# A change to a kernel

A Trainium2 kernel in raw Bass. Each change is traced through the code before it is run; then its result is given, and at the end why.

## The inputs

From the reference program:

~~~python
kernel_name = 'mk_vit_tower_cls_d2_tok_img256_r4_d49b25'
~~~

The reference program's inputs, by name, type and shape:

~~~text
x: float32 [32, 3, 64, 64]
cls_tok: float32 [1, 1, 64]
L0_tok_W: float32 [64, 768]
L0_tok_b: float32 [64]
L0_attn_W_qk: float32 [2, 64, 64]
L0_attn_b_qk: float32 [2, 64]
L0_attn_W_v: float32 [64, 64]
L0_attn_b_v: float32 [64]
L0_attn_gamma: float32 [64]
L0_attn_beta: float32 [64]
L0_ffn_W_fx: float32 [64, 512]
L0_ffn_b_fx: float32 [512]
L0_ffn_W_x: float32 [64, 512]
L0_ffn_b_x: float32 [512]
L0_ffn_W_slice: float32 [64, 64]
L0_ffn_b_slice: float32 [64]
L0_ffn_W_q: float32 [64, 64]
L0_ffn_W_k: float32 [64, 64]
L0_ffn_W_v: float32 [64, 64]
L0_ffn_W_out: float32 [512, 64]
L0_ffn_b_out: float32 [64]
L0_ffn_temperature: float32 [1, 8, 1, 1]
L1_attn_Wq: float32 [64, 64]
L1_attn_Wk: float32 [64, 64]
L1_attn_Wv: float32 [64, 64]
L1_attn_Wo: float32 [64, 64]
L1_ffn_gate_w: float32 [64, 16]
L1_ffn_gate_b: float32 [16]
L1_ffn_w1: float32 [16, 64, 128]
L1_ffn_w2: float32 [16, 64, 128]
L1_ffn_w3: float32 [16, 128, 64]
~~~

## The kernel

This version passes the check below. Parts that the changes do not touch are left out, as marked.

~~~python
from contextlib import ExitStack
import concourse.bass as bass
from concourse import mybir
F32 = mybir.dt.float32
F32R = mybir.dt.float32r
ALU = mybir.AluOpType
ACT = mybir.ActivationFunctionType
AX_X = mybir.AxisListType.X
EPS = 1e-5
def vit_tower_kernel(nc, x, cls_tok, tok_W, tok_b, a0_W_qk, a0_b_qk, a0_W_v, a0_b_v, a0_gamma, a0_beta,
                     f0_W_fx, f0_b_fx, f0_W_x, f0_b_x, f0_W_slice, f0_b_slice, f0_W_q, f0_W_k, f0_W_v,
                     f0_W_out, f0_b_out, f0_temperature, a1_Wq, a1_Wk, a1_Wv, a1_Wo,
                     f1_gate_w, f1_gate_b, f1_w1, f1_w2, f1_w3, out):
    B, C, IMG, _ = x.shape
    D = cls_tok.shape[2]
    PATCH = 16
    HP = IMG // PATCH
    N = HP * HP + 1
    G = 6
    R = G * N
    NT = -(-B // G)
    TP = NT * R
    T = B * N
    H = f0_temperature.shape[1]
    HH = H // 2
    S = f0_W_slice.shape[1]
    E, _, HID = f1_w1.shape
    A = D + 1
# ... lines 29 to 34 left out
    LOW = 32
# ... lines 36 to 38 left out
    with ExitStack() as ctx:
# ... lines 40 to 43 left out
        bank = [ctx.enter_context(nc.psum_tensor(f"bank{i}", [128, 512], F32)) for i in range(8)]
# ... lines 45 to 52 left out
        tokb = sb("tokb", [D, 1])
        cls = sb("cls", [D, 1])
        wk_a = sb("wk_a", [A, D])
        wq_a = sb("wq_a", [A, D])
        wv_a = sb("wv_a", [A, D])
        gamma = sb("gamma", [D, 1])
        beta = sb("beta", [D, 1])
        wfx_a = sb("wfx_a", [A, H * D])
        wx_a = sb("wx_a", [A, H * D])
        wslice = sb("wslice", [128, S])
        bslice = sb("bslice", [D + 1, S])
        wq2 = sb("wq2", [128, D])
        wk2 = sb("wk2", [128, D])
        wv2 = sb("wv2", [D, 2, D])
        wout = sb("wout", [128, HH, D])
        bout = sb("bout", [D, 1])
        temp = sb("temp", [128, H])
        l1q = sb("l1q", [D, D])
        l1k = sb("l1k", [D, D])
        l1v = sb("l1v", [D, D])
        l1o = sb("l1o", [D, D])
        gate_a = sb("gate_a", [A, E])
        w3 = sb("w3", [HID, E, D])
        ident = sb("ident", [128, 128])
        EPSC = sb("eps_col", [128, 1])
        imgmask = sb("imgmask", [R, G])
        same = sb("same", [R, R])
        causal = sb("causal", [R, R])
        fold = sb("fold", [A, D])
        pickb = sb("pickb", [A, 2 * D])
        ONE = sb("one_col", [128, 1])
        rev = sb("rev", [R, E])
        pick = sb("pick", [LOW + E, E], F32R)
        tokwT = sb("tokwT", [128, NCH, D])
        wfxT = sb("wfxT", [128, HH, 2, D])
        wxT = sb("wxT", [128, HH, 2, D])
        wvT = sb("wvT", [128, D])
        rtemp = sb("rtemp", [128, H])
        ws = sb("ws", [128, H, S])
        wsh, wsl = (sb(n, [128, H, S], F32R) for n in ("wsh", "wsl"))
        qT = sb("qT", [128, HH, 2, D])
        kT = sb("kT", [128, HH, 2, D])
        gramh, graml = (sb(n, [128, H, 2 * D], F32R) for n in ("gramh", "graml"))
        wvo = sb("wvo", [128, HH, D])
        voh, vol = (sb(n, [128, H, D], F32R) for n in ("voh", "vol"))
        g1 = sb("g1", [D, D])
        l1oT = sb("l1oT", [D, D])
        vo1 = sb("vo1", [D, D])
        hT0 = sb("hT0", [D, TP])
# ... lines 102 to 110 left out
        xT = sb("xT", [A, TP])
# ... lines 112 to 115 left out
        smT = sb("smT", [D, TP])
        q0T = sb("q0T", [D, TP])
        qsT = sb("qsT", [D, TP])
# ... lines 119 to 142 left out
        etx = sb("etx", [128, 3, H, R])
# ... lines 144 to 156 left out
        with ExitStack() as early:
            xre = early.enter_context(nc.sbuf_tensor("xre", [128, 2, CH], F32))
            kexp = early.enter_context(nc.sbuf_tensor("kexp", [D, T], F32))
            sm = early.enter_context(nc.sbuf_tensor("sm", [R, NT, D], F32))
            vexp = early.enter_context(nc.sbuf_tensor("vexp", [R, 2, G, D], F32))
        fe = sb("fe", [128, 2, G // 2, H, S])
        with ExitStack() as early:
            t1h, t1l = (early.enter_context(nc.sbuf_tensor(n, [2 * D, H, T], F32R)) for n in ("t1h", "t1l"))
# ... lines 165 to 173 stand in the diff
            t1_ps t1_hi t1_lo s_ps s_max s_sub s_exp s_sum s_rec s_w n_sum n_eps n_rec s_n m_ps m_sb z_ps z_sb sn_ps snT_sb
            l_ps u_max u_sub u_exp u_sum u_rec u_w et_ps et_sb r_ps r_sb p_ps p_sb vo_ps2 vo_sb2 o_ps o_sb ot_ps
            t_ps t_sb
# ... lines 177 to 184 stand in the diff
            sp.dma_start(tokw[:, :], tok_W).then_inc(s["tokw_in"], 16)
# ... lines 186 to 192 stand in the diff
                sp.dma_start(w2[half, :, :], f1_w2.rearrange("e d f -> d e f")).then_inc(s["w12_in"], 16)
            sp.wait_ge(s["e_res"], 1)
            ov = out.rearrange("b n d -> (b n) d")
            full = NT - 1
# ... lines 197 to 206 stand in the diff
            if k >= 2:
                engine.wait_ge(s["pix_ps"], k - 1)
            v = xin[:, c, :].rearrange("p (i w j) -> p w i j", i=PATCH, w=HP)
            copy(xre[:, k % 2, :].rearrange("p (w i j) -> p w i j", w=HP, i=IH),
# ... lines 211 to 253 stand in the diff
                if k >= 2:
                    act.wait_ge(s["tok_ps"], k - 1)
                evac(pixT[:, 0, :], bank[0][:, :]).then_inc(s["pix_even"], 1)
            act.wait_ge(s["tok_ps"], NCH)
            for j in range(HP):
                nc.scalar.activation(
                    hT0[:, 0:T].rearrange("p (b n) -> p b n", n=N)[:, :, 1 + j::HP],
                    bank[2][0:D, j * B * HP:(j + 1) * B * HP].rearrange("p (b a) -> p b a", a=HP),
                    ACT.Identity, bias=tokb[:, 0:1]).then_inc(s["tok_sb"], 1)
            loads = [0]
# ... lines 264 to 279 stand in the diff
            act.wait_ge(s["v_ps"], 1)
# ... lines 281 to 298 stand in the diff
                    act.wait_ge(s["s_w"], t - 1)
                nc.scalar.activation(sexp[0:rows[t], t % 2], sexp[0:rows[t], t % 2], ACT.Exp).then_inc(s["s_exp"], 1)
            def blocks(t):
# ... lines 302 to 305 left out
                for i in range(2):
                    for j in range(2):
                        src, dst = (slice(a * S, (a + 1) * S) for a in (i, j))
                        def view(a):
                            return a.rearrange("p k (q i n) -> p k q i n", q=G // 2, i=2)[:, :, 0:np_, j, :]
                        evac(view(etx[dst, t % 3, i::2, :]),
                             view(bank[4][src, 0:HH * R].rearrange("p (k r) -> p k r", k=HH))).then_inc(s["et_sb"], 1)
            def spread_z(t):
# ... lines 314 to 316 left out
                for i in range(imgs[t]):
                    nc.scalar.activation(zx[0:rows[t], t % 2, i, :], bank[7][0:rows[t], :], ACT.Copy,
                                         scale=imgmask[0:rows[t], i:i + 1]).then_inc(s["z_sb"], 1)
# ... lines 320 to 372 left out
            evac(vt1[:, :, :], bank[4][0:R, 0:NT * D].rearrange("p (t d) -> p t d", t=NT)).then_inc(s["v_sb"], 1)
            layernorm(3)
            evac(xS[0:D, 0:FIRST], bank[6][0:D, 0:FIRST]).then_inc(s["x_hi"], 1)
# ... lines 376 to 379 left out
            evac(dispT[0:E, 0:FIRST], bank[4][0:E, 0:FIRST]).then_inc(s["d_sb"], 1)
            evac(dispT[0:E, FIRST:TP], bank[5][0:E, 0:TP - FIRST]).then_inc(s["d_sb"], 1)
            for n in range(2 * E):
# ... lines 383 to 386 left out
            act.wait_ge(s["e_out"], 2 * E)
            for i in range(2):
# ... lines 389 to 443 stand in the diff
                    pool.wait_ge(s["lam_ps"], t - 1)
                nc.gpsimd.tensor_tensor(vexp[:, 0], v0[:, t:t + 1, :].to_broadcast([R, G, D]),
                                        imgmask[:, :].unsqueeze(2).to_broadcast([R, G, D]), ALU.mult).then_inc(s["vexp_p"], 1)
            def weights(t):
# ... lines 448 to 450 left out
                rt = rows[t]
                nc.gpsimd.tensor_tensor(sw[0:rt, t % 2], sexp[0:rt, t % 2],
                                        srec[0:rt, t, :].unsqueeze(2).to_broadcast([rt, H, S]), ALU.mult).then_inc(s["s_w"], 1)
            def scaled(t):
                for p in range(pairs[t]):
                    pool.wait_ge(s["u_rec"], sum(pairs[0:t]) + p + 1)
                    nc.gpsimd.tensor_tensor(fe[:, t % 2, p], fe[:, t % 2, p],
                                            urec[:, t % 2, p, :].unsqueeze(2).to_broadcast([128, H, S]), ALU.mult).then_inc(s["u_w"], 1)
# ... lines 459 to 464 left out
            pool.wait_ge(s["w12_in"], 4 * 16)
            for wi, hi in ((w1, w1h), (w2, w2h)):
                nc.gpsimd.tensor_copy(hi[:, :, :], wi[:, :, :]).then_inc(s["w_hi"], 1)
            for j, (wi, hi, lo) in enumerate(((w1, w1h, w1l), (w2, w2h, w2l))):
                pool.wait_ge(s["w_hi"], j + 1)
                nc.gpsimd.tensor_tensor(lo[:, :, :], wi[:, :, :], hi[:, :, :].bitcast(F32), ALU.subtract).then_inc(s["w_lo"], 1)
        @block.vector
# ... lines 472 to 500 stand in the diff
            for k in range(1, NCH, 2):
                reorder(k, dve, cp, s["re_odd"])
# ... lines 503 to 505 left out
                cp(pixT[:, 1, :], bank[1][:, :]).then_inc(s["pix_odd"], 1)
            dve.wait_ge(s["small_in"], 5 * 16)
            cp(hT0[:, 0:T].rearrange("p (b n) -> p b n", n=N)[:, :, 0:1],
# ... lines 509 to 515 stand in the diff
                nc.vector.scalar_tensor_tensor(out=xc[:, :, :], in0=musum[:, :].unsqueeze(2).to_broadcast([R, NT, D]),
                                               scalar=-1.0 / D, in1=h[:, :, :], op0=ALU.mult, op1=ALU.add).then_inc(s["ln_cen"], 1)
                dve.wait_ge(s["ln_sq"], k + 1)
                nc.vector.tensor_reduce(vsum[:, :], sq[:, :, :], AX_X, ALU.add).then_inc(s["ln_var"], 1)
                dve.wait_ge(s["ln_std"], k + 1)
                nc.vector.reciprocal(rstd[:, :], std[:, :]).then_inc(s["ln_rstd"], 1)
# ... lines 522 to 527 stand in the diff
            for i in range(2):
                dve.wait_ge(s["k_ps"], i + 1)
                nc.vector.tensor_reduce(kmax[:, i * XC:(i + 1) * XC], bank[i][0:D, 0:HALF].rearrange("p (b n) -> p b n", n=N),
                                        AX_X, ALU.max).then_inc(s["k_max"], 1)
                dve.wait_ge(s["k_max"], i + 1)
                nc.vector.tensor_tensor(kexp[:, i * HALF:(i + 1) * HALF].rearrange("p (b n) -> p b n", n=N),
                                        bank[i][0:D, 0:HALF].rearrange("p (b n) -> p b n", n=N),
                                        kmax[:, i * XC:(i + 1) * XC].unsqueeze(2).to_broadcast([D, XC, N]),
                                        ALU.subtract).then_inc(s["k_sub"], 1)
            dve.wait_ge(s["k_exp"], 1)
            kv = kexp[:, :].rearrange("p (b n) -> p b n", n=N)
            nc.vector.tensor_reduce(ksum[:, :], kv, AX_X, ALU.add).then_inc(s["k_sum"], 1)
            dve.wait_ge(s["k_sum"], 1)
            nc.vector.reciprocal(krec[:, :], ksum[:, :]).then_inc(s["k_rec"], 1)
            dve.wait_ge(s["k_rec"], 1)
            nc.vector.tensor_tensor(smT[:, 0:T].rearrange("p (b n) -> p b n", n=N), kv,
                                    krec[:, :].unsqueeze(2).to_broadcast([D, B, N]), ALU.mult).then_inc(s["k_sm"], 1)
# ... lines 545 to 566 left out
            def split_tokens(j, feats):
# ... lines 568 to 570 left out
                nc.vector.tensor_tensor(xS[D:D + feats, FIRST:TP], bank[7][0:feats, 0:TP - FIRST],
                                        xS[0:feats, FIRST:TP].bitcast(F32), ALU.subtract).then_inc(s["x_lo"], 1)
                dve.wait_ge(s["x_hi"], j + 1)
                nc.vector.tensor_tensor(xS[D:D + feats, 0:FIRST], bank[6][0:feats, 0:FIRST],
                                        xS[0:feats, 0:FIRST].bitcast(F32), ALU.subtract).then_inc(s["x_lo"], 1)
            def mask_attention(k, op_scalar):
                dve.wait_ge(s["at_ps"], k + 1)
                for b_, t0, t1_ in ((0, 0, NT - 1), (1, NT - 1, NT)):
                    src = bank[b_][0:R, 0:(t1_ - t0) * R].rearrange("p (t r) -> p t r", r=R)
                    m = (same if k == 0 else causal)[:, :].unsqueeze(1).to_broadcast([R, t1_ - t0, R])
                    if k == 0:
                        i_ = nc.vector.tensor_tensor(att[:, t0:t1_, :], src, m, ALU.mult)
                    else:
                        i_ = nc.vector.scalar_tensor_tensor(out=att[:, t0:t1_, :], in0=src, scalar=0.0, in1=m,
                                                            op0=ALU.max, op1=ALU.mult)
                    i_.then_inc(s["at_sb"], 1)
# ... lines 587 to 596 stand in the diff
                dve.wait_ge(s["t1_hi"], n + 1)
                nc.vector.tensor_tensor(t1l[:, hd, i * HALF:(i + 1) * HALF], bank[3 + n % 4][:, 0:HALF],
                                        t1h[:, hd, i * HALF:(i + 1) * HALF].bitcast(F32), ALU.subtract).then_inc(s["t1_lo"], 1)
            def slice_softmax(t):
                rt = rows[t]
                ps = bank[0][0:rt, :].rearrange("p (h g) -> p h g", h=H)
                dve.wait_ge(s["s_ps"], t + 1)
                nc.vector.tensor_reduce(smax[0:rt, t, :], ps, AX_X, ALU.max).then_inc(s["s_max"], 1)
# ... lines 605 to 607 left out
                nc.vector.tensor_tensor(sexp[0:rt, t % 2], ps, smax[0:rt, t, :].unsqueeze(2).to_broadcast([rt, H, S]),
                                        ALU.subtract).then_inc(s["s_sub"], 1)
            def slice_sum(t):
                rt = rows[t]
# ... lines 612 to 615 left out
            def norms(t):
                rt, im = rows[t], imgs[t]
                ps = bank[4][:, 0:HH * R].rearrange("p (k i n) -> p k i n", k=HH, i=G)[:, :, 0:im, :]
# ... lines 619 to 629 left out
            def mask_pairs(ps_sem, dst, heads_of, sb_sem, t, used):
                rt = rows[t]
# ... lines 632 to 639 left out
            def slice_attention_softmax(t, p):
                if 0 <= t < NT and p < pairs[t]:
                    u = sum(pairs[0:t]) + p
                    ps = bank[5 + u % 2][:, :].rearrange("p (h g) -> p h g", h=H)
# ... lines 644 to 657 left out
            for i in range(NT + 3):
# ... lines 659 to 673 left out
                if i >= 3:
                    mask_pairs(s["p_ps"], pT, (slice(0, H, 2), slice(1, H, 2)), s["p_sb"], i - 3, s["o_ps"])
# ... lines 676 to 678 left out
                if i < NT:
                    mask_pairs(s["m_ps"], mm, (slice(0, HH), slice(HH, H)), s["m_sb"], i, s["z_ps"])
# ... lines 681 to 686 stand in the diff
            layernorm(3)
            split_tokens(1, D)
            steps = [0]
            def step(ins):
                steps[0] += 1
                ins.then_inc(s["g_step"], 1)
# ... lines 693 to 699 left out
            nc.vector.tensor_tensor(gd[:, :, :], gps, over(gmax), ALU.subtract).then_inc(s["g_sub"], 1)
# ... lines 701 to 718 left out
            nc.vector.tensor_tensor(dispT[LOW:LOW + E, FIRST:TP], bank[5][0:E, 0:TP - FIRST], dispT[0:E, FIRST:TP].bitcast(F32), ALU.subtract).then_inc(s["d_lo"], 1)
            for n in range(2 * E):
                dve.wait_ge(s["e_silu"], n + 1)
                dve.wait_ge(s["e2_ps"], n + 1)
                nc.vector.tensor_tensor(hid[:, n % 2, :], silu[:, n % 2, :], bank[2 + n % 2][:, 0:HALF], ALU.mult).then_inc(s["e_hid"], 1)
# ... lines 724 to 727 left out
                nc.vector.tensor_tensor(hidw[:, n % 2, :], hid[:, n % 2, :], bank[4 + n % 2][:, 0:HALF], ALU.mult).then_inc(s["e_w"], 1)
            dve.wait_ge(s["e_fin"], 1)
            nc.vector.tensor_tensor(xn[:, :, :], h[:, :, :], bank[0][0:R, 0:NT * D].rearrange("p (t d) -> p t d", t=NT),
                                    ALU.add).then_inc(s["e_res"], 1)
        @block.tensor
        def _(pe):
            def mm_(o, l, r, start=True, stop=True):
# ... lines 735 to 783 stand in the diff
                if k < NCH:
                    pe.wait_ge(s["re_odd"] if k % 2 else s["re_even"], k // 2 + 1)
                    if k >= 2:
                        pe.wait_ge(pixels(k - 2), (k - 2) // 2 + 1)
                    for w in range(HP):
                        last = tr(bank[k % 2][:, w * 128:(w + 1) * 128], xre[:, k % 2, w * 128:(w + 1) * 128], 128)
                    last.then_inc(s["pix_ps"], 1)
                if k >= 1:
# ... lines 792 to 798 stand in the diff
            def layernorm(k):
                pe.wait_ge(s["ln_xn"], k + 1)
                for t in range(NT):
                    b_, c0 = (6, t * R) if t < NT - 1 else (7, 0)
# ... lines 803 to 810 stand in the diff
                last = mm_(bank[4][0:R, t * D:(t + 1) * D], xT[:, t * R:(t + 1) * R], wv_a[:, :])
# ... lines 812 to 819 stand in the diff
            pe.wait_ge(s["sm_sb"], 1)
            pe.wait_ge(s["q_sb"], 2)
            for t in range(NT):
# ... lines 823 to 825 left out
                    pe.wait_ge(s["vexp_p"], t // 2 + 1)
                if t >= 4:
# ... lines 828 to 833 stand in the diff
                for t in range(NT):
                    b_, c0 = (0, t * R) if t < NT - 1 else (1, 0)
                    last = mm_(bank[b_][0:R, c0:c0 + R], left[0:D, t * R:(t + 1) * R], right[0:D, t * R:(t + 1) * R])
                last.then_inc(s["at_ps"], 1)
                pe.wait_ge(s["at_sb"], 2 * (k + 1))
            attention(smT, qsT, 0)
            for t in range(NT):
                mm_(bank[5][0:R, t * D:(t + 1) * D], att[:, t, :], v0[:, t, :], True, False)
# ... lines 842 to 848 stand in the diff
                for n in range(2 * H):
                    i, hd = divmod(n, H)
                    if n >= 4:
                        pe.wait_ge(s["t1_lo"], n - 3)
                    cols = slice(i * HALF, (i + 1) * HALF)
                    mm_(bank[3 + n % 4][:, 0:HALF], gramh[:, hd, :], xS[:, cols], True, False)
                    mm_(bank[3 + n % 4][:, 0:HALF], graml[:, hd, :], xS[:, cols], False, True).then_inc(s["t1_ps"], 1)
# ... lines 856 to 861 stand in the diff
                if t >= 1:
                    pe.wait_ge(s["s_sub"], t)
                if t >= 4:
                    pe.wait_ge(s["vo_sb2"], t - 3)
                mm_(bank[0][0:rows[t], :], xS[:, slots(t)], flat(wsh), True, False)
                mm_(bank[0][0:rows[t], :], xS[:, slots(t)], flat(wsl), False, True).then_inc(s["s_ps"], 1)
            def weights_T(t):
                rt = rows[t]
# ... lines 870 to 877 left out
            def token_products(t):
                rt = rows[t]
# ... lines 880 to 888 left out
            def z(t):
                rt = rows[t]
# ... lines 891 to 897 left out
            def slices(t):
                rt = rows[t]
# ... lines 900 to 905 left out
            def logits(t, p):
                if 0 <= t < NT and p < pairs[t]:
                    rt = rows[t]
# ... lines 909 to 935 left out
            def products_back(t):
                rt = rows[t]
# ... lines 938 to 943 left out
            def output(t):
                rt = rows[t]
# ... lines 946 to 992 left out
            for t in range(NT):
                last = mm_(bank[3][0:R, t * E:(t + 1) * E], xT[:, t * R:(t + 1) * R], gate_a[:, :])
            last.then_inc(s["g_ps"], 1)
            pe.wait_ge(s["moe_in"], 16)
            pe.wait_ge(s["g_disp"], 1)
            for t in range(NT):
# ... lines 999 to 1005 stand in the diff
                e, i = divmod(n, 2)
                pe.wait_ge(s["e_w"], n + 1)
                mm_(bank[6 + i][0:D, 0:HALF], w3[:, e, :], hidw[:, n % 2, :], e == 0, e == E - 1).then_inc(s["e_out"], 1)
            for n in range(2 * E):
                e, i = divmod(n, 2)
                cols = slice(i * HALF, (i + 1) * HALF)
# ... lines 1012 to 1054 left out
~~~

## The check

Each version is built for the chip and then run in the instruction-level simulator with its race detector on. The run must end, and the outputs must be finite and agree with the reference within bounds. A version can fail by a data race, a semaphore race, a deadlock, NaN or inf, wrong values, a read of memory that it has not written, or a refusal by the build. The simulator fills memory that was never written with NaN and refuses most reads of bytes that still belong to an earlier tile.

## Change 1, to the kernel above

~~~diff
--- before.py
+++ after.py
@@ -165,9 +165,9 @@
         with ExitStack() as early:
             w1, w2 = (early.enter_context(nc.sbuf_tensor(n, [2 * D, E, HID], F32)) for n in ("w1", "w2"))
         w1l, w2l, w1h, w2h = (sb(n, [2 * D, E, HID], F32R) for n in ("w1l", "w2l", "w1h", "w2h"))
-        names = """x_in0 x_in1 x_in2 tokw_in a0_in f0_in l1_in moe_in w12_in small_in const
+        names = """x_in0 x_in1 x_in2 tokw_in a0_in f0_in l1_in moe_in w12_in small_in fx_in ident const late
             tokwT_ps tokwT_sb re_even re_odd pix_ps pix_even pix_odd tok_ps tok_sb htm_ps h_upd
-            wT_ps wT_sb ab_ps ab_sb gram_ps gram_hi gram_sb ws_ps ws_sb ws_hi ws_lo rt wvo_ps wvo_sb vo_ps vo_hi vo_sb l1_ps l1_sb l1b_ps l1b_sb
+            wT_ps wT_sb ab_ps ab_sb pick gram_ps gram_hi gram_sb ws_ps ws_sb ws_hi ws_lo rt wvo_ps wvo_sb vo_ps vo_hi vo_sb l1_ps l1_sb l1b_ps l1b_sb
             ln_sum ln_cen ln_sq ln_var ln_std ln_rstd ln_xn ln_ps ln_xT
             k_ps q_ps v_ps k_max k_sub k_exp k_sum k_rec k_sm q_sb v_sb sm_ps sm_sb vexp_d vexp_p lam_ps bn_st bn_mv bn_std
             bn_rstd bn_a bn_m bn_c q_scaled at_ps at_sb ao_ps
@@ -177,8 +177,13 @@
             w_hi w_lo x_pad x_hi x_hi_last x_lo g_ps g_max g_sub g_exp g_step g_disp d_zero d_ps d_sb d_lo e1_ps e2_ps db_ps e_silu e_hid e_w e_out e_outT e_fin
             e_res stored""".split()
         s = {n: sem(n) for n in names}
-        CONSTS = 25 + N + E
+        CONSTS = 20
+        LATE = 3 + N + E
         block = ctx.enter_context(nc.Block())
+        def row(v):
+            return v.rearrange("(a n) -> a n", a=1)
+        def col(v):
+            return v.rearrange("(n a) -> n a", a=1)
         @block.sync
         def _(sp):
             xv = x.rearrange("b c (hp i) w -> c b hp (i w)", hp=HP)
@@ -186,7 +191,25 @@
             for c in range(C):
                 for b0 in range(0, B, B // 4):
                     sp.dma_start(xin[b0 * HP:(b0 + B // 4) * HP, c, :], xv[c, b0:b0 + B // 4]).then_inc(s[f"x_in{c}"], 16)
-            sp.dma_start(w3[:, :, :], f1_w3.rearrange("e f d -> f e d")).then_inc(s["moe_in"], 16)
+            for group, loads in (
+                    ("small_in", ((tokb[:, :], col(tok_b)), (cls[:, :], col(cls_tok.rearrange("a b d -> (a b d)"))),
+                                  (bout[:, :], col(f0_b_out)), (gamma[:, :], col(a0_gamma)), (beta[:, :], col(a0_beta)))),
+                    ("fx_in", ((wfx_a[0:D, :], f0_W_fx), (wfx_a[D:A, :], row(f0_b_fx)),
+                               (wx_a[0:D, :], f0_W_x), (wx_a[D:A, :], row(f0_b_x)),
+                               (wv2[:, 0, :], f0_W_v), (wv2[:, 1, :], f0_W_v))),
+                    ("a0_in", ((wk_a[0:D, :], a0_W_qk[1]), (wk_a[D:A, :], a0_b_qk[1:2, :]),
+                               (wq_a[0:D, :], a0_W_qk[0]), (wq_a[D:A, :], a0_b_qk[0:1, :]),
+                               (wv_a[0:D, :], a0_W_v), (wv_a[D:A, :], row(a0_b_v)))),
+                    ("f0_in", ((wq2[0:D, :], f0_W_q), (wq2[D:128, :], f0_W_q), (wk2[0:D, :], f0_W_k), (wk2[D:128, :], f0_W_k),
+                               (wout[:, :, :], f0_W_out.rearrange("(a p) d -> p a d", p=128)),
+                               (wslice[0:D, :], f0_W_slice), (wslice[D:128, :], f0_W_slice),
+                               (bslice[0:1, :], row(f0_b_slice)), (bslice[D:D + 1, :], row(f0_b_slice)),
+                               (temp[:, :], f0_temperature.rearrange("a h b c -> a (h b c)").to_broadcast([128, H])))),
+                    ("l1_in", ((l1q[:, :], a1_Wq), (l1k[:, :], a1_Wk), (l1v[:, :], a1_Wv), (l1o[:, :], a1_Wo),
+                               (gate_a[0:D, :], f1_gate_w), (gate_a[D:A, :], row(f1_gate_b)))),
+                    ("moe_in", ((w3[:, :, :], f1_w3.rearrange("e f d -> f e d")),))):
+                for dst, src in loads:
+                    sp.dma_start(dst, src).then_inc(s[group], 16)
             sp.wait_ge(s["m_ps"], NT)
             for half in (slice(0, D), slice(D, 2 * D)):
                 sp.dma_start(w1[half, :, :], f1_w1.rearrange("e d f -> d e f")).then_inc(s["w12_in"], 16)
@@ -197,10 +220,6 @@
             sp.dma_start(ov[0:full * R, :].rearrange("(t p) d -> p t d", p=R), xn[:, 0:full, :]).then_inc(s["stored"], 16)
             sp.dma_start(ov[full * R:T, :], xn[0:rows[full], full, :]).then_inc(s["stored"], 16)
             sp.wait_ge(s["stored"], 32)
-        def row(v, n=1):
-            return v.rearrange("(a n) -> a n", a=n)
-        def col(v):
-            return v.rearrange("(n a) -> n a", a=1)
         def reorder(k, engine, copy, done):
             c, ih = divmod(k, PATCH // IH)
             engine.wait_ge(s[f"x_in{c}"], 4 * 16)
@@ -211,43 +230,10 @@
                  v[:, :, ih * IH:(ih + 1) * IH, :]).then_inc(done, 1)
         @block.scalar
         def _(act):
-            for dst, src in ((wfx_a[0:D, :], f0_W_fx), (wfx_a[D:A, :], row(f0_b_fx)),
-                             (wx_a[0:D, :], f0_W_x), (wx_a[D:A, :], row(f0_b_x)),
-                             (wslice[0:D, :], f0_W_slice), (wslice[D:128, :], f0_W_slice), (bslice[0:1, :], row(f0_b_slice)), (bslice[D:D + 1, :], row(f0_b_slice)),
-                             (wq2[0:D, :], f0_W_q), (wq2[D:128, :], f0_W_q), (wk2[0:D, :], f0_W_k), (wk2[D:128, :], f0_W_k),
-                             (wv2[:, 0, :], f0_W_v), (wv2[:, 1, :], f0_W_v),
-                             (wout[:, :, :], f0_W_out.rearrange("(a p) d -> p a d", p=128)),
-                             (temp[:, :], f0_temperature.rearrange("a h b c -> a (h b c)").to_broadcast([128, H]))):
-                act.dma_start(dst, src).then_inc(s["f0_in"], 16)
             def evac(dst, src):
                 return nc.scalar.activation(dst, src, ACT.Copy)
             act.wait_ge(s["tokwT_ps"], 1)
             evac(tokwT[:, :, :], bank[0][:, 0:NCH * D].rearrange("p (k d) -> p k d", k=NCH)).then_inc(s["tokwT_sb"], 1)
-            def twice(ps):
-                return ps[:, 0:HH * D].rearrange("p (k d) -> p k d", k=HH).unsqueeze(2).to_broadcast([128, HH, 2, D])
-            act.wait_ge(s["wT_ps"], 1)
-            evac(wfxT[:, :, :, :], twice(bank[1])).then_inc(s["wT_sb"], 1)
-            act.wait_ge(s["wT_ps"], 2)
-            evac(wxT[:, :, :, :], twice(bank[2])).then_inc(s["wT_sb"], 1)
-            act.wait_ge(s["wT_ps"], 3)
-            evac(wvT[:, :], bank[3][:, 0:D]).then_inc(s["wT_sb"], 1)
-            act.wait_ge(s["ab_ps"], 1)
-            nc.scalar.activation(qT[:, :, :, :], twice(bank[4]), ACT.Copy, scale=float(D) ** -0.5).then_inc(s["ab_sb"], 1)
-            act.wait_ge(s["ab_ps"], 2)
-            evac(kT[:, :, :, :], twice(bank[5])).then_inc(s["ab_sb"], 1)
-            act.wait_ge(s["wvo_ps"], 1)
-            evac(wvo[:, :, :], bank[6][:, 0:HH * D].rearrange("p (k d) -> p k d", k=HH)).then_inc(s["wvo_sb"], 1)
-            act.wait_ge(s["gram_ps"], 1)
-            for i in range(2):
-                evac(gramh[:, i::2, :], bank[i][:, :].rearrange("p (k d) -> p k d", k=HH)).then_inc(s["gram_hi"], 1)
-            act.wait_ge(s["vo_ps"], 1)
-            for i in range(2):
-                evac(voh[:, i::2, :], bank[6 + i][:, 0:HH * D].rearrange("p (k d) -> p k d", k=HH)).then_inc(s["vo_hi"], 1)
-            act.wait_ge(s["l1_ps"], 1)
-            evac(g1[:, :], bank[4][0:D, 0:D]).then_inc(s["l1_sb"], 1)
-            evac(l1oT[:, :], bank[4][0:D, D:2 * D]).then_inc(s["l1_sb"], 1)
-            act.wait_ge(s["l1b_ps"], 1)
-            evac(vo1[:, :], bank[5][0:D, 0:D]).then_inc(s["l1b_sb"], 1)
             for k in range(0, NCH, 2):
                 reorder(k, act, evac, s["re_even"])
                 act.wait_ge(s["pix_ps"], k + 1)
@@ -264,16 +250,40 @@
             def tables(function):
                 nc.scalar.activation(spare[:, loads[0]:loads[0] + 1], EPSC[0:1, 0:1], function)
                 loads[0] += 1
-            def layernorm(k):
+            def layernorm(k, while_waiting=lambda: None):
                 tables(ACT.Sqrt)
                 act.wait_ge(s["ln_cen"], k + 1)
                 nc.scalar.activation(sq[:, :, :], xc[:, :, :], ACT.Square).then_inc(s["ln_sq"], 1)
                 act.wait_ge(s["ln_var"], k + 1)
                 nc.scalar.activation(std[:, :], vsum[:, :], ACT.Sqrt, bias=EPSC[0:R, 0:1], scale=1.0 / D).then_inc(s["ln_std"], 1)
                 tables(ACT.Exp)
+                while_waiting()
                 act.wait_ge(s["ln_ps"], k + 1)
                 evac(xT[0:D, 0:FIRST], bank[6][0:D, 0:FIRST]).then_inc(s["ln_xT"], 1)
-            layernorm(0)
+            def twice(ps):
+                return ps[:, 0:HH * D].rearrange("p (k d) -> p k d", k=HH).unsqueeze(2).to_broadcast([128, HH, 2, D])
+            def folded_first():
+                act.wait_ge(s["wT_ps"], 1)
+                evac(wfxT[:, :, :, :], twice(bank[0])).then_inc(s["wT_sb"], 1)
+                act.wait_ge(s["wT_ps"], 2)
+                evac(wxT[:, :, :, :], twice(bank[1])).then_inc(s["wT_sb"], 1)
+                act.wait_ge(s["wT_ps"], 3)
+                evac(wvT[:, :], bank[2][:, 0:D]).then_inc(s["wT_sb"], 1)
+            def folded_second():
+                act.wait_ge(s["ab_ps"], 1)
+                nc.scalar.activation(qT[:, :, :, :], twice(bank[6]), ACT.Copy, scale=float(D) ** -0.5).then_inc(s["ab_sb"], 1)
+                act.wait_ge(s["ab_ps"], 2)
+                evac(kT[:, :, :, :], twice(bank[7])).then_inc(s["ab_sb"], 1)
+                act.wait_ge(s["wvo_ps"], 1)
+                evac(wvo[:, :, :], bank[5][:, 0:HH * D].rearrange("p (k d) -> p k d", k=HH)).then_inc(s["wvo_sb"], 1)
+            def folded_third():
+                act.wait_ge(s["gram_ps"], 1)
+                for i in range(2):
+                    evac(gramh[:, i::2, :], bank[i][:, :].rearrange("p (k d) -> p k d", k=HH)).then_inc(s["gram_hi"], 1)
+                act.wait_ge(s["vo_ps"], 1)
+                for i in range(2):
+                    evac(voh[:, i::2, :], bank[2 + i][:, 0:HH * D].rearrange("p (k d) -> p k d", k=HH)).then_inc(s["vo_hi"], 1)
+            layernorm(0, folded_first)
             for i in range(2):
                 act.wait_ge(s["q_ps"], i + 1)
                 evac(q0T[:, i * HALF:(i + 1) * HALF], bank[2 + i][0:D, 0:HALF]).then_inc(s["q_sb"], 1)
@@ -281,18 +291,24 @@
             evac(v0[:, :, :], bank[4][0:R, 0:NT * D].rearrange("p (t d) -> p t d", t=NT)).then_inc(s["v_sb"], 1)
             act.wait_ge(s["k_sub"], 2)
             nc.scalar.activation(kexp[:, :], kexp[:, :], ACT.Exp).then_inc(s["k_exp"], 1)
+            folded_second()
             act.wait_ge(s["sm_ps"], 1)
             evac(sm[:, :, :], bank[5][0:R, 0:NT * D].rearrange("p (t d) -> p t d", t=NT)).then_inc(s["sm_sb"], 1)
             tables(ACT.Sqrt)
             act.wait_ge(s["bn_mv"], 1)
             nc.scalar.activation(bnl[:, :], mv[:, 1:2], ACT.Sqrt, bias=EPSC[0:D, 0:1]).then_inc(s["bn_std"], 1)
-            layernorm(1)
+            layernorm(1, folded_third)
             act.wait_ge(s["x_pad"], 2)
             evac(xS[0:D - 1, 0:FIRST], bank[6][0:D - 1, 0:FIRST]).then_inc(s["x_hi"], 1)
             def product_parts(n):
                 i, hd = divmod(n, H)
                 act.wait_ge(s["t1_ps"], n + 1)
                 evac(t1h[:, hd, i * HALF:(i + 1) * HALF], bank[3 + n % 4][:, 0:HALF]).then_inc(s["t1_hi"], 1)
+            act.wait_ge(s["l1_ps"], 1)
+            evac(g1[:, :], bank[4][0:D, 0:D]).then_inc(s["l1_sb"], 1)
+            evac(l1oT[:, :], bank[4][0:D, D:2 * D]).then_inc(s["l1_sb"], 1)
+            act.wait_ge(s["l1b_ps"], 1)
+            evac(vo1[:, :], bank[5][0:D, 0:D]).then_inc(s["l1b_sb"], 1)
             def slice_exp(t):
                 act.wait_ge(s["s_sub"], t + 1)
                 if t >= 2:
@@ -389,55 +405,47 @@
                 evac(hT0[:, i * HALF:(i + 1) * HALF], bank[6 + i][0:D, 0:HALF]).then_inc(s["e_outT"], 1)
         @block.gpsimd
         def _(pool):
-            for dst, src in ((tokb[:, :], col(tok_b)), (cls[:, :], col(cls_tok.rearrange("a b d -> (a b d)"))),
-                             (bout[:, :], col(f0_b_out)), (gamma[:, :], col(a0_gamma)), (beta[:, :], col(a0_beta))):
-                pool.dma_start(dst, src).then_inc(s["small_in"], 16)
-            for dst, src in ((wk_a[0:D, :], a0_W_qk[1]), (wk_a[D:A, :], a0_b_qk[1:2, :]),
-                             (wq_a[0:D, :], a0_W_qk[0]), (wq_a[D:A, :], a0_b_qk[0:1, :]),
-                             (wv_a[0:D, :], a0_W_v), (wv_a[D:A, :], row(a0_b_v))):
-                pool.dma_start(dst, src).then_inc(s["a0_in"], 16)
-            for dst, src in ((l1q[:, :], a1_Wq), (l1k[:, :], a1_Wk), (l1v[:, :], a1_Wv), (l1o[:, :], a1_Wo),
-                             (gate_a[0:D, :], f1_gate_w), (gate_a[D:A, :], row(f1_gate_b))):
-                pool.dma_start(dst, src).then_inc(s["l1_in"], 16)
-            made = [0]
-            def link(ins):
-                made[0] += 1
-                ins.then_inc(s["const"], 1)
-                pool.wait_ge(s["const"], made[0])
-            def select(t, pattern, base, mult, op, fill):
+            made = {"ident": 0, "const": 0, "late": 0}
+            def link(ins, what):
+                made[what] += 1
+                ins.then_inc(s[what], 1)
+                pool.wait_ge(s[what], made[what])
+            def fill(t, value, what="const"):
+                link(nc.gpsimd.memset(t, value), what)
+            def select(t, pattern, base, mult, op, value, what="const"):
                 link(nc.gpsimd.affine_select(out=t, in_=t, pattern=pattern, base=base, channel_multiplier=mult,
-                                             compare_op=op, fill=fill))
-            link(nc.gpsimd.memset(ident[:, :], 0.0))
-            select(ident[:, :], [[-1, 128]], 0, 1, ALU.not_equal, 1.0)
-            link(nc.gpsimd.memset(xT[D:A, :], 1.0))
-            link(nc.gpsimd.memset(hT0[:, T:TP], 0.0))
-            link(nc.gpsimd.memset(pickb[:, :], 0.0))
-            link(nc.gpsimd.memset(pickb[:, D - 1::D], 1.0))
-            link(nc.gpsimd.memset(ONE[:, :], 1.0))
-            link(nc.gpsimd.memset(fold[:, :], 0.0))
+                                             compare_op=op, fill=value), what)
+            fill(ident[:, :], 0.0, "ident")
+            select(ident[:, :], [[-1, 128]], 0, 1, ALU.not_equal, 1.0, "ident")
+            fill(fold[:, :], 0.0)
             select(fold[:, :], [[-1, D]], 0, 1, ALU.not_equal, 1.0)
             select(fold[:, :], [[0, D]], 1 - D, 1, ALU.not_equal, -1.0)
-            link(nc.gpsimd.memset(fold[:, D - 1:D], 0.0))
-            link(nc.gpsimd.memset(fold[D:A, D - 1:D], 1.0))
-            link(nc.gpsimd.memset(smT[:, T:TP], 0.0))
-            link(nc.gpsimd.memset(q0T[:, T:TP], 0.0))
-            link(nc.gpsimd.memset(qsT[:, T:TP], 0.0))
-            link(nc.gpsimd.memset(EPSC[:, :], EPS))
-            link(nc.gpsimd.memset(imgmask[:, :], 1.0))
+            fill(fold[:, D - 1:D], 0.0)
+            fill(fold[D:A, D - 1:D], 1.0)
+            fill(pickb[:, :], 0.0)
+            fill(pickb[:, D - 1::D], 1.0)
+            fill(ONE[:, :], 1.0)
+            fill(EPSC[:, :], EPS)
+            fill(xT[D:A, :], 1.0)
+            for pad in (hT0, smT, q0T, qsT):
+                fill(pad[:, T:TP], 0.0)
+            fill(imgmask[:, :], 1.0)
             select(imgmask[:, :], [[-N, G]], 0, 1, ALU.is_ge, 0.0)
             select(imgmask[:, :], [[N, G]], N - 1, -1, ALU.is_ge, 0.0)
             same3 = same[:, :].rearrange("p (i n) -> p i n", i=G)
-            link(nc.gpsimd.memset(same[:, :], 1.0))
+            fill(same[:, :], 1.0)
             select(same3, [[-N, G], [0, N]], 0, 1, ALU.is_ge, 0.0)
             select(same3, [[N, G], [0, N]], N - 1, -1, ALU.is_ge, 0.0)
+            assert made["const"] == CONSTS
+            fill(etx[:, :, :, :], 0.0, "late")
             causal3 = causal[:, :].rearrange("p (i n) -> p i n", i=G)
             for l in range(N):
-                link(nc.gpsimd.memset(causal3[:, :, l:l + 1], 1.0 / max(l, 1)))
-            select(causal3, [[-N, G], [0, N]], 0, 1, ALU.is_ge, 0.0)
-            select(causal3, [[N, G], [1, N]], 0, -1, ALU.is_ge, 0.0)
+                fill(causal3[:, :, l:l + 1], 1.0 / max(l, 1), "late")
+            select(causal3, [[-N, G], [0, N]], 0, 1, ALU.is_ge, 0.0, "late")
+            select(causal3, [[N, G], [1, N]], 0, -1, ALU.is_ge, 0.0, "late")
             for e in range(E):
-                link(nc.gpsimd.memset(rev[:, e:e + 1], float(E - e)))
-            link(nc.gpsimd.memset(etx[:, :, :, :], 0.0))
+                fill(rev[:, e:e + 1], float(E - e), "late")
+            assert made["late"] == LATE
             for t in range(0, NT, 2):
                 pool.wait_ge(s["v_sb"], 1)
                 if t >= 2:
@@ -472,29 +480,9 @@
         def _(dve):
             def cp(dst, src):
                 return nc.vector.tensor_copy(dst, src)
-            dve.wait_ge(s["f0_in"], 16 * 16)
-            nc.vector.tensor_scalar(rtemp[:, :], temp[:, :], 0.1, 5.0, ALU.max, ALU.min).then_inc(s["rt"], 1)
-            dve.wait_ge(s["rt"], 1)
-            nc.vector.reciprocal(rtemp[:, :], rtemp[:, :]).then_inc(s["rt"], 1)
-            dve.wait_ge(s["rt"], 2)
-            dve.wait_ge(s["ws_ps"], 1)
-            for i in range(2):
-                nc.vector.tensor_tensor(ws[:, i::2, :], bank[2 + 5 * i][:, 0:HH * S].rearrange("p (k g) -> p k g", k=HH),
-                                        rtemp[:, i::2].unsqueeze(2).to_broadcast([128, HH, S]), ALU.mult).then_inc(s["ws_sb"], 1)
-            dve.wait_ge(s["ws_sb"], 2)
-            cp(wsh[:, :, :], ws[:, :, :]).then_inc(s["ws_hi"], 1)
-            dve.wait_ge(s["ws_hi"], 1)
-            nc.vector.tensor_tensor(wsl[:, :, :], ws[:, :, :], wsh[:, :, :].bitcast(F32), ALU.subtract).then_inc(s["ws_lo"], 1)
-            for i in range(2):
-                dve.wait_ge(s["gram_hi"], i + 1)
-                nc.vector.tensor_tensor(graml[:, i::2, :], bank[i][:, :].rearrange("p (k d) -> p k d", k=HH),
-                                        gramh[:, i::2, :].bitcast(F32), ALU.subtract).then_inc(s["gram_sb"], 1)
-            for i in range(2):
-                dve.wait_ge(s["vo_hi"], i + 1)
-                nc.vector.tensor_tensor(vol[:, i::2, :], bank[6 + i][:, 0:HH * D].rearrange("p (k d) -> p k d", k=HH),
-                                        voh[:, i::2, :].bitcast(F32), ALU.subtract).then_inc(s["vo_sb"], 1)
             dve.wait_ge(s["const"], CONSTS)
-            nc.vector.tensor_tensor(pick[:, :], ident[0:LOW + E, 0:E], ident[0:LOW + E, LOW:LOW + E], ALU.add).then_inc(s["rt"], 1)
+            dve.wait_ge(s["ident"], 2)
+            nc.vector.tensor_tensor(pick[:, :], ident[0:LOW + E, 0:E], ident[0:LOW + E, LOW:LOW + E], ALU.add).then_inc(s["pick"], 1)
             nc.vector.tensor_copy(dispT[0:LOW, :], ident[0:LOW, LOW:LOW + 1].to_broadcast([LOW, TP])).then_inc(s["d_zero"], 1)
             nc.vector.tensor_copy(xS[D // 2:D, :], ONE[D // 2:D, 0:1].to_broadcast([D // 2, TP])).then_inc(s["x_pad"], 1)
             nc.vector.tensor_copy(xS[D + D // 2:2 * D, :], ident[D + D // 2:2 * D, 0:1].to_broadcast([D // 2, TP])).then_inc(s["x_pad"], 1)
@@ -509,7 +497,7 @@
                cls[:, 0:1].unsqueeze(1).to_broadcast([D, B, 1])).then_inc(s["tok_sb"], 1)
             dve.wait_ge(s["htm_ps"], 1)
             cp(h[:, :, :], bank[3][0:R, 0:NT * D].rearrange("p (t d) -> p t d", t=NT)).then_inc(s["h_upd"], 1)
-            def layernorm(k):
+            def layernorm(k, while_waiting=lambda: None):
                 dve.wait_ge(s["h_upd"], k + 1)
                 nc.vector.tensor_reduce(musum[:, :], h[:, :, :], AX_X, ALU.add).then_inc(s["ln_sum"], 1)
                 dve.wait_ge(s["ln_sum"], k + 1)
@@ -522,6 +510,7 @@
                 dve.wait_ge(s["ln_rstd"], k + 1)
                 nc.vector.tensor_tensor(xn[:, :, :], xc[:, :, :], rstd[:, :].unsqueeze(2).to_broadcast([R, NT, D]),
                                         ALU.mult).then_inc(s["ln_xn"], 1)
+                while_waiting()
                 dve.wait_ge(s["ln_ps"], k + 1)
                 cp(xT[0:D, FIRST:TP], bank[7][0:D, 0:TP - FIRST]).then_inc(s["ln_xT"], 1)
             layernorm(0)
@@ -587,10 +576,32 @@
             def residual(k, ps):
                 nc.vector.tensor_tensor(h[:, :, :], h[:, :, :], ps[0:R, 0:NT * D].rearrange("p (t d) -> p t d", t=NT),
                                         ALU.add).then_inc(s["h_upd"], 1)
+            dve.wait_ge(s["f0_in"], 10 * 16)
+            nc.vector.tensor_scalar(rtemp[:, :], temp[:, :], 0.1, 5.0, ALU.max, ALU.min).then_inc(s["rt"], 1)
+            dve.wait_ge(s["rt"], 1)
+            nc.vector.reciprocal(rtemp[:, :], rtemp[:, :]).then_inc(s["rt"], 1)
+            dve.wait_ge(s["rt"], 2)
+            dve.wait_ge(s["ws_ps"], 1)
+            for i in range(2):
+                nc.vector.tensor_tensor(ws[:, i::2, :], bank[6 + i][:, 0:HH * S].rearrange("p (k g) -> p k g", k=HH),
+                                        rtemp[:, i::2].unsqueeze(2).to_broadcast([128, HH, S]), ALU.mult).then_inc(s["ws_sb"], 1)
             mask_attention(0, None)
+            dve.wait_ge(s["ws_sb"], 2)
+            cp(wsh[:, :, :], ws[:, :, :]).then_inc(s["ws_hi"], 1)
+            dve.wait_ge(s["ws_hi"], 1)
+            nc.vector.tensor_tensor(wsl[:, :, :], ws[:, :, :], wsh[:, :, :].bitcast(F32), ALU.subtract).then_inc(s["ws_lo"], 1)
+            def folded_low():
+                for i in range(2):
+                    dve.wait_ge(s["gram_hi"], i + 1)
+                    nc.vector.tensor_tensor(graml[:, i::2, :], bank[i][:, :].rearrange("p (k d) -> p k d", k=HH),
+                                            gramh[:, i::2, :].bitcast(F32), ALU.subtract).then_inc(s["gram_sb"], 1)
+                for i in range(2):
+                    dve.wait_ge(s["vo_hi"], i + 1)
+                    nc.vector.tensor_tensor(vol[:, i::2, :], bank[2 + i][:, 0:HH * D].rearrange("p (k d) -> p k d", k=HH),
+                                            voh[:, i::2, :].bitcast(F32), ALU.subtract).then_inc(s["vo_sb"], 1)
             dve.wait_ge(s["ao_ps"], 1)
             residual(0, bank[5])
-            layernorm(1)
+            layernorm(1, folded_low)
             split_tokens(0, D - 1)
             def product_parts(n):
                 i, hd = divmod(n, H)
@@ -681,6 +692,7 @@
             dve.wait_ge(s["ot_ps"], 1)
             residual(1, bank[5])
             layernorm(2)
+            dve.wait_ge(s["late"], LATE)
             mask_attention(1, None)
             dve.wait_ge(s["ao_ps"], 2)
             residual(2, bank[5])
@@ -735,49 +747,55 @@
                 return nc.tensor.matmul(o, l, r, start=start, stop=stop)
             def tr(o, i, n):
                 return nc.tensor.transpose(o, i, ident[0:n, 0:n])
-            pe.wait_ge(s["const"], CONSTS)
+            pe.wait_ge(s["ident"], 2)
             pe.wait_ge(s["tokw_in"], 16)
             for k in range(NCH):
                 last = tr(bank[0][:, k * D:(k + 1) * D], tokw[:, k * 128:(k + 1) * 128], D)
             last.then_inc(s["tokwT_ps"], 1)
-            pe.wait_ge(s["f0_in"], 16 * 16)
-            for b_, w in ((1, wfx_a), (2, wx_a)):
-                for k in range(HH):
-                    last = mm_(bank[b_][:, k * D:(k + 1) * D], w[:, k * 128:(k + 1) * 128], fold[:, :])
-                last.then_inc(s["wT_ps"], 1)
-            tr(bank[3][:, 0:D], wv2[:, :, :].rearrange("p a d -> p (a d)"), D).then_inc(s["wT_ps"], 1)
-            pe.wait_ge(s["wT_sb"], 3)
             heads = [(hd // 2, slice((hd % 2) * D, (hd % 2 + 1) * D)) for hd in range(H)]
-            for b_, w in ((4, wq2), (5, wk2)):
+            def once(w):
+                return w.rearrange("p a d -> p (a d)")
+            def fold_first():
+                pe.wait_ge(s["fx_in"], 6 * 16)
+                pe.wait_ge(s["const"], CONSTS)
+                for b_, w in ((0, wfx_a), (1, wx_a)):
+                    for k in range(HH):
+                        last = mm_(bank[b_][:, k * D:(k + 1) * D], w[:, k * 128:(k + 1) * 128], fold[:, :])
+                    last.then_inc(s["wT_ps"], 1)
+                tr(bank[2][:, 0:D], wv2[:, :, :].rearrange("p a d -> p (a d)"), D).then_inc(s["wT_ps"], 1)
+            def fold_second():
+                pe.wait_ge(s["f0_in"], 10 * 16)
+                for b_, w in ((6, wq2), (7, wk2)):
+                    for k, half in heads:
+                        last = mm_(bank[b_][half, k * D:(k + 1) * D], w[half, :], wfxT[half, k, 0, :])
+                    last.then_inc(s["ab_ps"], 1)
                 for k, half in heads:
-                    last = mm_(bank[b_][half, k * D:(k + 1) * D], w[half, :], wfxT[half, k, 0, :])
-                last.then_inc(s["ab_ps"], 1)
-            for k, half in heads:
-                last = mm_(bank[6][half, k * D:(k + 1) * D], wvT[half, :], wout[half, k, :])
-            last.then_inc(s["wvo_ps"], 1)
-            for hd, (k, half) in enumerate(heads):
-                o = bank[2 + 5 * (hd % 2)][:, k * S:(k + 1) * S]
-                mm_(o, wxT[half, k, :, :].rearrange("p a d -> p (a d)"), wslice[half, :], True, False)
-                last = mm_(o, pickb[half.start:half.start + 1, :], bslice[half.start:half.start + 1, :], False, True)
-            last.then_inc(s["ws_ps"], 1)
-            pe.wait_ge(s["ab_sb"], 2)
+                    last = mm_(bank[5][half, k * D:(k + 1) * D], wvT[half, :], wout[half, k, :])
+                last.then_inc(s["wvo_ps"], 1)
+            def fold_logits():
+                pe.wait_ge(s["ab_sb"], 2)
+                for i in range(2):
+                    half = slice(i * D, (i + 1) * D)
+                    for k in range(HH):
+                        mm_(bank[6 + i][:, k * S:(k + 1) * S], once(wxT[half, k, :, :]), wslice[half, :], True, False)
+                    last = mm_(bank[6 + i][:, 0:HH * S], pickb[i * D:i * D + 1, :],
+                               bslice[i * D:i * D + 1, :].unsqueeze(1).to_broadcast([1, HH, S]), False, True)
+                last.then_inc(s["ws_ps"], 1)
+            def fold_third():
+                pe.wait_ge(s["wvo_sb"], 1)
+                for hd, (k, half) in enumerate(heads):
+                    last = mm_(bank[hd % 2][:, k * 2 * D:(k + 1) * 2 * D], once(kT[half, k, :, :]), once(qT[half, k, :, :]))
+                last.then_inc(s["gram_ps"], 1)
+                for hd, (k, half) in enumerate(heads):
+                    last = mm_(bank[2 + hd % 2][:, k * D:(k + 1) * D], once(wfxT[half, k, :, :]), wvo[half, k, :])
+                last.then_inc(s["vo_ps"], 1)
+            def fold_layer1():
+                pe.wait_ge(s["l1_in"], 6 * 16)
+                mm_(bank[4][0:D, 0:D], l1q[:, :], l1k[:, :])
+                tr(bank[4][0:D, D:2 * D], l1o[:, :], D).then_inc(s["l1_ps"], 1)
+                pe.wait_ge(s["l1_sb"], 2)
+                mm_(bank[5][0:D, 0:D], l1v[:, :], l1oT[:, :]).then_inc(s["l1b_ps"], 1)
             pe.wait_ge(s["tokwT_sb"], 1)
-            for hd, (k, half) in enumerate(heads):
-                last = mm_(bank[hd % 2][:, k * 2 * D:(k + 1) * 2 * D], kT[half, k, :, :].rearrange("p a d -> p (a d)"),
-                           qT[half, k, :, :].rearrange("p a d -> p (a d)"))
-            last.then_inc(s["gram_ps"], 1)
-            pe.wait_ge(s["wvo_sb"], 1)
-            pe.wait_ge(s["ws_sb"], 2)
-            for hd, (k, half) in enumerate(heads):
-                last = mm_(bank[6 + hd % 2][:, k * D:(k + 1) * D], wfxT[half, k, :, :].rearrange("p a d -> p (a d)"), wvo[half, k, :])
-            last.then_inc(s["vo_ps"], 1)
-            pe.wait_ge(s["l1_in"], 6 * 16)
-            mm_(bank[4][0:D, 0:D], l1q[:, :], l1k[:, :])
-            tr(bank[4][0:D, D:2 * D], l1o[:, :], D).then_inc(s["l1_ps"], 1)
-            pe.wait_ge(s["l1_sb"], 2)
-            mm_(bank[5][0:D, 0:D], l1v[:, :], l1oT[:, :]).then_inc(s["l1b_ps"], 1)
-            pe.wait_ge(s["gram_sb"], 2)
-            pe.wait_ge(s["ws_sb"], 2)
             def pixels(k):
                 return s["pix_odd"] if k % 2 else s["pix_even"]
             for k in range(NCH + 1):
@@ -792,7 +810,6 @@
                     pe.wait_ge(pixels(k - 1), (k - 1) // 2 + 1)
                     mm_(bank[2][0:D, :], tokwT[:, k - 1, :], pixT[:, (k - 1) % 2, :], k == 1, k == NCH).then_inc(s["tok_ps"], 1)
             pe.wait_ge(s["tok_sb"], HP + 1)
-            pe.wait_ge(s["vo_sb"], 2)
             for t in range(NT):
                 last = tr(bank[3][0:R, t * D:(t + 1) * D], hT0[:, t * R:(t + 1) * R], D)
             last.then_inc(s["htm_ps"], 1)
@@ -803,8 +820,10 @@
                     last = tr(bank[b_][0:D, c0:c0 + R], xn[:, t, :], R)
                 last.then_inc(s["ln_ps"], 1)
                 pe.wait_ge(s["ln_xT"], 2 * (k + 1))
+            fold_first()
             layernorm(0)
             pe.wait_ge(s["a0_in"], 6 * 16)
+            pe.wait_ge(s["wT_sb"], 3)
             for i in range(2):
                 mm_(bank[i][0:D, 0:HALF], wk_a[:, :], xT[:, i * HALF:(i + 1) * HALF]).then_inc(s["k_ps"], 1)
             for t in range(NT):
@@ -812,8 +831,9 @@
             last.then_inc(s["v_ps"], 1)
             for i in range(2):
                 mm_(bank[2 + i][0:D, 0:HALF], wq_a[:, :], xT[:, i * HALF:(i + 1) * HALF]).then_inc(s["q_ps"], 1)
+            fold_second()
             pe.wait_ge(s["k_sm"], 1)
-            pe.wait_ge(s["l1b_sb"], 1)
+            pe.wait_ge(s["wvo_sb"], 1)
             for t in range(NT):
                 last = tr(bank[5][0:R, t * D:(t + 1) * D], smT[:, t * R:(t + 1) * R], D)
             last.then_inc(s["sm_ps"], 1)
@@ -828,6 +848,7 @@
                     pe.wait_ge(s["bn_st"], t - 3)
                 mm_(bank[t % 4][0:D, 0:imgs[t] * D], sm[:, t, :],
                     vexp[:, t % 2, 0:imgs[t], :]).then_inc(s["lam_ps"], 1)
+            fold_logits()
             pe.wait_ge(s["bn_st"], NT)
             pe.wait_ge(s["q_scaled"], 1)
             def attention(left, right, k):
@@ -842,7 +863,11 @@
                 last = mm_(bank[5][0:R, t * D:(t + 1) * D], q0T[:, t * R:(t + 1) * R],
                            bnc[:, 0:1].to_broadcast([D, D]), False, True)
             last.then_inc(s["ao_ps"], 1)
+            fold_third()
+            pe.wait_ge(s["ws_sb"], 2)
             layernorm(1)
+            pe.wait_ge(s["h_upd"], 2)
+            fold_layer1()
             def flat(w):
                 return w[:, :, :].rearrange("p h d -> p (h d)")
             def token_product_operands():
@@ -856,6 +881,8 @@
                 pe.wait_ge(s["t1_lo"], 2 * H)
             pe.wait_ge(s["x_lo"], 2)
             pe.wait_ge(s["ws_lo"], 1)
+            pe.wait_ge(s["vo_sb"], 2)
+            pe.wait_ge(s["l1b_sb"], 1)
             def slots(t):
                 return slice(t * R, t * R + rows[t])
             def slice_logits(t):
@@ -999,7 +1026,7 @@
                 b_, c0 = (4, t * R) if t < NT - 1 else (5, 0)
                 last = tr(bank[b_][0:E, c0:c0 + R], gw[:, t, :], R)
             last.then_inc(s["d_ps"], 1)
-            pe.wait_ge(s["rt"], 3)
+            pe.wait_ge(s["pick"], 1)
             pe.wait_ge(s["w_lo"], 2)
             pe.wait_ge(s["x_lo"], 4)
             def down(n):
~~~

### Trace

1. The hunks, in order.
 - Names: adds semaphores `fx_in`, `ident`, `late`, `pick`; `CONSTS = 20`, `LATE = 3 + N + E`.
 - `sync`: takes over the weight loads that ACT and Pool queued, in groups `small_in`, `fx_in`, `a0_in`, `f0_in`, `l1_in`.
 - `scalar`: DMAs go; the weight evacuations become `folded_first/second/third`, with banks changed (`wfxT` 0, `wxT` 1, `wvT` 2, `qT` 6, `kT` 7, `wvo` 5, `voh` 2 and 3).
 - `gpsimd`: constants split over `ident`, `const`, `late`; `etx`, `causal` and `rev` become late.
 - `vector`: `ws` work moves after the batch norm, reading banks 6 and 7; `folded_low` runs in `layernorm(1)`; a `late` wait is added.
 - `tensor`: the folds are spread over the first block; `fold_logits` reorders the matmuls and joins the bias matmuls.

2. Shapes. `xin` uses B*HP partitions and `bank[2]` holds HP*B*HP columns; the bank widths fit B=32, HP=4, N=17, R=102, NT=6, D=64, H=8, HH=4, S=64, NCH=6.

3. Do the constant counts agree with the asserts? `ident`: fill and select, 2. `const`: `fold` 5, `pickb` 2, `ONE` 1, `EPSC` 1, `xT` 1, four pads, `imgmask` 3, `same` 3, total 20. `late`: `etx` 1, N fills, 2 selects, E fills, total 3+N+E. Both asserts hold.

4. Do the load counts agree? `small_in` 5, `fx_in` 6, `a0_in` 6, `f0_in` 2+2+1+2+2+1=10, `l1_in` 6, `moe_in` 1. The waits are 5*16, 6*16, 6*16, 10*16, 6*16 and 16. They match. `row` and `col` are now defined before the sync block uses them.

5. Is `EPSC` written before ACT's `tables(ACT.Sqrt)`? PE now waits for `ident` only before `tokwT_ps`. DVE, however, waits `const` ≥ 20 before its odd reorders; `pix_odd` feeds PE, and ACT waits `tok_ps` ≥ NCH. That chain covers `EPSC` and the `hT0` pad.

6. Is `etx` zeroed before ACT's `blocks` writes it? Pool waits for its own `late` steps before its first `vexp` product, and PE waits `vexp_p` before the lambda matmuls that all later slice work follows. Ordered. `causal` and `rev` are read after `dve.wait_ge(s["late"], LATE)`.

7. Is `tokb` loaded before ACT's bias read? The read follows `act.wait_ge(s["tok_ps"], NCH)`. The only `small_in` wait printed is on DVE, after its last `pixT` copy, so `tok_ps` = 6 does not imply it. Before the change, PE waited `l1_in` ahead of the pixels, a later group on the Pool queue that also carried `tokb`. The Trainium skill's DMA page says completion is not FIFO per issuing engine, so that was no semaphore order either. Now SP queues `small_in` after the `x_in` loads that ACT waits for, and even the queue argument is gone. This is an unordered read. In time it comes well after the load, behind several pixel chunks; whether the detector, which accepted the older form, reports it cannot be read from the lines.

8. Banks in `fold_first`. Banks 0 and 1 were last read by the pixel copies, and PE waited for both `pixels(4)` and `pixels(5)`. Bank 2 was read by the `hT0` activations; `tok_sb` ≥ HP+1 = 5 counts all five increments. Keys overwrite banks 0 and 1, and queries bank 2, after `wT_sb` ≥ 3. Safe.

9. Banks in `fold_second`. Banks 6 and 7 were freed by `ln_xT` ≥ 2. Bank 5 is evacuated to `wvo` before `sm` is transposed into it, by `pe.wait_ge(s["wvo_sb"], 1)`. ACT reaches `folded_second` after `k_exp`, which needs only `k_sub`, so no cycle forms with PE's `k_sm` wait.

10. Banks in `fold_third`. Banks 0 and 1 held attention scores, released by `at_sb` ≥ 2. Banks 2 and 3 held lambda products, released by `bn_st` ≥ NT. `layernorm(1)` writes banks 6 and 7 after `ws_sb` ≥ 2. ACT's and DVE's readers of each gram bank are chained by `gram_hi`, and `vo_hi` does the same for banks 2 and 3.

11. `fold_layer1` writes bank 5 after `h_upd` ≥ 2, when the residual has read it. Bank 4's `v0` evacuation precedes ACT's `k_exp`, which PE observes through `k_sm`. The later product loop starts after `l1b_sb` ≥ 1.

12. Do the accumulation groups in `fold_logits` keep their partial sums? The removed code ran, per head, `mm_(o, ..., True, False)` and at once the bias `mm_(o, ..., False, True)` on the same columns. The new loop, for `i=0`, bank 6:
 - k=0: `start=True` on columns 0:64. Bits there are set.
 - k=1: `start=True` on 64:128. The Trainium skill's PSUM page states that a starting matmul clears the written bits over the whole 2 KiB bank in the quadrants it writes. The output has 128 partitions, so all four quadrants are cleared, columns 0:64 included; their data stay.
 - k=2: clears again, sets 128:192.
 - k=3: clears again, sets only 192:256.
 - Bias matmul: columns 0:256, `start=False`.

13. What does that last matmul do? Where the bit is clear it overwrites; where it is set it adds. Columns 192:256 receive product plus bias. Columns 0:192 receive the bias alone, and the products of heads k=0,1,2 are lost. For `i=1`, bank 7 behaves the same. Six of eight heads lose `W_x·W_slice`. No matmul on these banks comes between that could set the bits again.

14. Does the loss reach the output? DVE multiplies banks 6 and 7 by `rtemp` into `ws`, splits it into `wsh` and `wsl`, and `slice_logits` uses both. With only the bias columns left (`pickb` is one at each row's last feature), the slice softmax of six heads no longer depends on the other token features. On a chip values are finite but wrong, and they flow through the slice tokens into `out`. Operand legality is no obstacle: `bslice` broadcast to [1,4,64] is a 256-column moving operand.

15. Weighing. On a chip the lost sums in step 13 occur on every schedule and nothing printed restores them. The unordered `tokb` read is the other fault; it would turn the first failure into a data race if the detector reports it. No deadlock, NaN or build refusal emerged. The forecast is finite wrong values from the bank-wide clearing in `fold_logits`.

Verdict before the run: it gives wrong values (chance of passing: 5 in 100).

### Result

The version failed with a data race.

~~~text
RaceCondition: Single-core race (core 0)
READ(tokb) without proper synchronization with prior op WRITE(tokb) that updates small_in to 16, but this READ only waited on small_in >= 0. The prior op is SDMA packets on HWDGE queue of SP (qSPDynamicHW) engines 0,1,2,3,4,5,6,7,8,9,10,11,12,13,14,15 (#13 on engine 0).
Prior Instruction I-65 :  SP DMACopy out=[dt.float32@tokb_set:[[1, 64], [1, 1]]] in=[dt.float32@in_L0_tok_b_dram_set:[[1, 64], [1, 1]]] queue=qSPDynamicHW mode=Copy oob_is_err=True cce_op=AluOpType.bypass single_packet=False ant_dge_precooked=False  update:S[small_in]+=16
Current Instruction I-129 : ACT Activation wait:S[tok_ps]>=6 out=[dt.float32@hT0_set+1:[[612, 64], [17, 32], [4, 4]]] in=[dt.float32@bank2_set:[[512, 64], [1, 128]], dt.float32@tokb_set:[[1, 64], [1, 1]], 1, 0] func=ActivationFunctionType.Identity  update:S[tok_sb]++1
~~~

## Trying a fix

Step 7 found this read: ACT's I-129, which waits only for `tok_ps` ≥ 6, takes `tokb` as bias while SP's load I-65 brings `small_in` to 16, and the read has seen `small_in` ≥ 0. ACT needs its own wait for 5*16. Steps 12-13's lost sums are mended too.

~~~diff
--- before.py
+++ after.py
@@ -241,4 +241,5 @@
                     act.wait_ge(s["tok_ps"], k - 1)
                 evac(pixT[:, 0, :], bank[0][:, :]).then_inc(s["pix_even"], 1)
+            act.wait_ge(s["small_in"], 5 * 16)
             act.wait_ge(s["tok_ps"], NCH)
             for j in range(HP):
@@ -777,8 +778,8 @@
                 for i in range(2):
                     half = slice(i * D, (i + 1) * D)
+                    mm_(bank[6 + i][:, 0:HH * S], pickb[i * D:i * D + 1, :],
+                        bslice[i * D:i * D + 1, :].unsqueeze(1).to_broadcast([1, HH, S]), True, False)
                     for k in range(HH):
-                        mm_(bank[6 + i][:, k * S:(k + 1) * S], once(wxT[half, k, :, :]), wslice[half, :], True, False)
-                    last = mm_(bank[6 + i][:, 0:HH * S], pickb[i * D:i * D + 1, :],
-                               bslice[i * D:i * D + 1, :].unsqueeze(1).to_broadcast([1, HH, S]), False, True)
+                        last = mm_(bank[6 + i][:, k * S:(k + 1) * S], once(wxT[half, k, :, :]), wslice[half, :], False, k == HH - 1)
                 last.then_inc(s["ws_ps"], 1)
             def fold_third():
~~~

All five `small_in` loads are queued on SP without a gate, so the ACT wait for 80 counts the whole group and cannot deadlock. In `fold_logits` one bias matmul now starts each bank and sets its 256 columns; the four products then add, and nothing clears them. The last product still carries `ws_ps`. Left are an accumulation-group check on the stop flag and races in left-out lines. Chance of passing: 75 in 100.

The patched version passed the check.

The pass confirms that the ACT wait for all five `small_in` loads cures the race; the patched version was not run on a chip. It keeps the SP load groups, the spread folds and the one bias matmul per bank, and gives up only ACT's freedom to start `hT0` before the rest of `small_in` lands. The `fold_logits` hunk was not tested alone, so the loss that it mends is not proven by a run.

## Why change 1 failed

The completion semaphore is what orders a DMA's data, by the Trainium skill's DMA page; only the full count means that all five loads have landed.

In the passing kernel `tokb` went first on the Pool queue, and PE waited for `l1_in`, `6 * 16`, on later loads of that queue before the pixel loop. By the same page a Pool-issued DMA posts its increment from all 16 engines, each landing after that engine's earlier writes. That likely gave the order the checker accepted. The change also moves that `l1_in` wait into `fold_layer1`, which PE runs only after this read. On a chip the moved read is unordered too; whether the load would ever be late is not settled.

The trace in hindsight. Step 7 found the pair, but step 15 ranked it second. Step 7's claim that the older form had no semaphore order either applied the rule for SP and ACT queues to a Pool queue, where all 16 engines post. So the older form was likely ordered, and its acceptance said nothing about the new one. After the move, the `x_in` loads that `tok_ps` leads to stand ahead of `tokb` on SP.

For a chip, steps 12 to 14 appear sound by the PSUM rule that step 12 states, but no run shows the loss: the race ended the first run, and the patched version no longer has it.

To carry over. When loads move to another DMA queue, list every reader of each destination and find the wait that reaches its completion semaphore; a wait on later loads of the old queue, at its old place, may have been the only protection.
